# A change to a kernel

A Trainium2 kernel in raw Bass. Each change is traced through the code before it is run; then its result is given, and at the end why.

## The inputs

The reference program's inputs, by name, type and shape:

~~~text
x: float32 [4, 1024, 256]
ctx_768: float32 [4, 64, 192]
L0_xattn_Wq1: float32 [256, 1024]
L0_xattn_Wk1: float32 [256, 1024]
L0_xattn_Wv1: float32 [256, 1024]
L0_xattn_Wo1: float32 [1024, 256]
L0_xattn_bo1: float32 [256]
L0_xattn_Wq2: float32 [256, 1024]
L0_xattn_Wk2: float32 [192, 1024]
L0_xattn_Wv2: float32 [192, 1024]
L0_xattn_Wo2: float32 [1024, 256]
L0_xattn_bo2: float32 [256]
L0_xattn_Wp: float32 [256, 2048]
L0_xattn_bp: float32 [2048]
L0_xattn_W2: float32 [1024, 256]
L0_xattn_b2: float32 [256]
L0_xattn_g1: float32 [256]
L0_xattn_be1: float32 [256]
L0_xattn_g2: float32 [256]
L0_xattn_be2: float32 [256]
L0_xattn_g3: float32 [256]
L0_xattn_be3: float32 [256]
~~~

## The kernel

This version passes the check below. Parts that the changes do not touch are left out, as marked.

~~~python
from collections import namedtuple
from contextlib import ExitStack
import concourse.bass as bass
from concourse import mybir
from concourse.alu_op_type import AluOpType as ALU
F32 = mybir.dt.float32
F32R = mybir.dt.float32r
ACT = mybir.ActivationFunctionType
AX = mybir.AxisListType
PART = 128
BANK = 512
EPS = 1e-5
SEMAPHORES = """
    x_loaded0 x_loaded1 cols_loaded ctx_loaded wkv2_loaded0 wkv2_loaded1 wkv2_loaded2 wkv2_loaded3 wqk_loaded wv_loaded wq2_loaded wo2_loaded
    wo1_loaded rows_loaded bp_loaded keys2_stored values2_stored keys2_loaded values2_loaded wp_loaded w2_loaded
    xf_loaded0 xf_loaded1 xf_loaded2 xf_loaded3 x1_stored x2_stored y_stored
    const mask_made padded wqk_split wv_split ffn_split probs_added bias_added bias3_added scaled2 keys2_lo
    ctx_turned ctx_product wq2_turned keys2_product values2_product ln_turned qk_projected v_projected first_scored0 first_scored1
    max_turned scored attended summed out1_product scored2 turned2 out2_product up_product down_product
    ctx_copied keys2_v values2_v ln_stats ln_agg ln_rstd ln_rows ln_negated hT_full_v hT_lo split_lo row_max max_in
    sum_inverse oT_scaled x1_added x2_added soft_max soft_sub soft_sum soft_inverse p2T_v gated u_lo y_added
    ln_root ln_centred ln_rows_a hT_hi hT_full kv2_a wq2T_in keys2_a values2_a split_hi v_copied shift_in exponential oT_written sum_copied
    keys2_hi keys2_lo_v exp2_first exp2 p2T_a gelu u_hi values2_hi values2_lo
"""
Semaphores = namedtuple("Semaphores", SEMAPHORES.split())
class Waits:
    def __init__(self, engine):
        self.engine, self.seen = engine, {}
    def wait_ge(self, semaphore, value):
        if self.seen.get(semaphore.name, 0) < value:
            self.engine.wait_ge(semaphore, value)
            self.seen[semaphore.name] = value
def numbered(keys):
    return {key: i + 1 for i, key in enumerate(keys)}
def block_kernel(nc, x, ctx, Wq1, Wk1, Wv1, Wo1, bo1, Wq2, Wk2, Wv2, Wo2, bo2, Wp, bp, W2, b2,
                 g1, be1, g2, be2, g3, be3, out):
    B, N, DIM = x.shape
    M, CD = ctx.shape[1:]
    INNER = Wq1.shape[1]
    DH = 64
    HEADS = INNER // DH
    HB = HEADS // 2
    HA = HEADS // 4
    SCALE = DH ** -0.5
    FF = W2.shape[0]
    KT = DIM // PART
    PAIRS = HEADS // 2
    TILES = N // PART
    CHUNKS = N // BANK
    TPC = BANK // PART
    FT = FF // PART
    CREST = CD - PART
    NCH = B * CHUNKS
    GROUPS_B = PAIRS // 4
    GROUPS = B * GROUPS_B
    BC = PAIRS * CHUNKS
    NC = B * BC
    PRING = PAIRS + 1
    ARING = 3
    NT = B * TILES
    ROUNDS = NC * TILES
    TERMS = ((0, 0), (0, 1), (1, 0))
    FIRST = ((0, 0),)
    stack = ExitStack()
    with stack:
        def sb(name, shape, dt=F32):
            return stack.enter_context(nc.sbuf_tensor(name, shape, dt))
        def ps(name, shape):
            return stack.enter_context(nc.psum_tensor(name, shape, F32))
        def overlay(*specs):
            with ExitStack() as scope:
                return [scope.enter_context(nc.sbuf_tensor(n, [PART, *shape], dt)) for n, shape, dt in specs]
        ident = sb("ident", [PART, PART])
# ... lines 74 to 79 left out
        hT = sb("hT", [PART, 2, KT, N], F32R)
# ... lines 81 to 94 left out
        (oT, pT, vT, acc, qk1, sums, qk0, shift, maxima, raw_qk, wqk, raw_v, wv, wo1) = overlay(
            ("oT", [PRING, N], F32),
            ("pT", [TILES, 2, BANK], F32),
            ("vT", [TILES, BANK], F32),
            ("acc", [ARING, 2, BANK], F32),
            ("qk1", [4, N], F32R),
# ... lines 101 to 109 left out
        qk = (qk0, qk1)
# ... lines 111 to 121 left out
        QF = 2 * FF // 4
# ... lines 123 to 157 left out
            ("probs_kept", [N + PART], F32),
            ("u_full", [3, BANK], F32))
        uT = (uT0, uT1)
        xf = xres[:, :, :, :].rearrange("p a (c t) n -> p (a c) t n", t=TPC)
        SC = [ps(f"score{i}", [PART, 2 * BANK]) for i in range(2)]
        FS = ps("first_score", [PART, 2 * BANK])
        PX = ps("attn_project", [PART, 2 * BANK])
        banks = {"S0a": SC[0][:, 0:BANK], "S0b": SC[0][:, BANK:], "S1a": SC[1][:, 0:BANK],
                 "S1b": SC[1][:, BANK:], "T0": FS[:, 0:BANK], "T1": FS[:, BANK:], "PV": PX[:, 0:BANK], "PJ": PX[:, BANK:]}
        keys2_dram = nc.dram_tensor("keys2_all", (PART, B, KT * INNER), F32, kind="Internal").ap()
        values2_dram = nc.dram_tensor("values2_all", (PART, B // 2, PAIRS, 2, DIM), F32, kind="Internal").ap()
        x1_dram = nc.dram_tensor("x_middle1", (B - 1, PART, TILES, DIM), F32, kind="Internal").ap()
        x2_dram = nc.dram_tensor("x_middle2", (NCH // 2, PART, TPC, DIM), F32, kind="Internal").ap()
        s = Semaphores(*(stack.enter_context(nc.semaphore(name)) for name in Semaphores._fields))
        x_loaded = (s.x_loaded0, s.x_loaded1)
        wkv2_loaded = (s.wkv2_loaded0, s.wkv2_loaded1, s.wkv2_loaded2, s.wkv2_loaded3)
        first_scored = (s.first_scored0, s.first_scored1)
        xf_loaded = (s.xf_loaded0, s.xf_loaded1, s.xf_loaded2, s.xf_loaded3)
        block = stack.enter_context(nc.Block())
        ORDER = [0, B - 1, *range(1, B - 1)]
        FORDER = [(i + NCH // 2) % NCH for i in range(NCH)]
        TURNS = [(norm, i) for norm in (1, 2, 3) for i in range(NCH)]
        turn_of = {key: i for i, key in enumerate(TURNS)}
        ROWS_A = [(norm, i) for norm, i in TURNS if norm == 1 and i >= CHUNKS or norm == 2 and i < CHUNKS]
        rows_of_a, rows_of_v = numbered(ROWS_A), numbered(key for key in TURNS if key not in ROWS_A)
        def full_by_a(key, k):
            return key[0] == 1 and key[1] < CHUNKS or k == 0 and (key not in ROWS_A or key[1] % 2)
# ... lines 185 to 196 left out
        qk_of = numbered((P, u) for P in range(B * PAIRS) for u in (0, 2, 1, 3))
        def rows_there(key):
            return ((s.ln_rows_a, TPC * rows_of_a[key]) if key in rows_of_a
                    else (s.ln_rows, TPC * rows_of_v[key]))
        def turned_by(key, k=KT - 1):
            return KT * turn_of[key] + k + 1
        def xf_loads(n):
            return n // 4 + (1 if n % 4 < CHUNKS else 0) - (1 if n >= NCH else 0)
        def summed_by(C):
            return C // 2 + 1 if C < NC - 2 else NC // 2 + C - (NC - 2)
        def weights_of(P):
            c = (P % PAIRS) * PART
            return slice(c, c + PART)
        CTX_BANKS = ("S0a", "S0b", "S1a", "S1b", "PV", "PJ")
        def fold_banks(n):
            return CTX_BANKS[2 * n % 6], CTX_BANKS[2 * n % 6 + 1]
        PASS_BANKS = (("T0", "T1"), ("PV", "PJ"))
        def next_part(C, n):
            return C, n // CHUNKS, n % CHUNKS
        def passed(C, t, half, head):
            return 2 * TILES * C + 2 * (CHUNKS * t + half) + head + 1
        def next_norm(b, c):
            return (1, CHUNKS * (b + 1) + c) if b + 1 < B else (2, c)
        def slot(C):
            P, c = divmod(C, CHUNKS)
            (b, n), D = divmod(C, BC), C // (4 * CHUNKS)
            jobs = [("max", C + 1, "T1")] if C + 1 < NC else []
            between = []
            if n - BC + 4 in range(CHUNKS if b + 1 < B else 1):
                between += [("ln", next_norm(b, n - BC + 4), k) for k in range(KT)]
            if b and n in (1, 2):
                between += [("out1", b - 1, TPC * (n - 1) + t) for t in range(TPC)]
            if C % (4 * CHUNKS) == 4 * CHUNKS - 1 and D + 1 < GROUPS:
                between += [("v", D + 1, jt) for jt in range(TILES)]
            through = ("PV", "T0") if between and between[0][0] == "ln" else ("PV", "S0b", "S1a")
            jobs += [(*job, through[i % len(through)]) for i, job in enumerate(between)]
            after = P + 1 + c
            if after < B * PAIRS:
                jobs += [("qk", after, 1 - c, "S1b"), ("qk", after, 3 - c, "PJ")]
            return jobs
        def last_out1(i):
            return ("PJ", "PV")[(i + (i == 2)) % 2]
        def v_slot(D, jt):
            return jt
        @block.tensor
        def _(e):
            need = Waits(e)
            free = dict.fromkeys(banks, ((s.const, 0),))
            def bank_free(*names):
                for name in names:
                    for semaphore, value in free[name]:
                        need.wait_ge(semaphore, value)
            def turn_half(key, k, bank):
                need.wait_ge(*rows_there(key))
                need.wait_ge(s.const, 2)
                bank_free(bank)
                for j in range(TPC):
                    last = e.transpose(banks[bank][:, j * PART:(j + 1) * PART],
                                       xn[:, j, k * PART:(k + 1) * PART], ident[:, :])
                last.then_inc(s.ln_turned, 1)
                free[bank] = ((s.hT_lo, turned_by(key, k)),)
            def turn_norm(key, through=("T0", "T1")):
                for k, bank in enumerate(through):
                    turn_half(key, k, bank)
            def normed(key):
                need.wait_ge(s.hT_hi, turned_by(key))
                need.wait_ge(s.hT_lo, turned_by(key))
            def context_turn():
                for a in range(2):
                    for k, rows_k in ((0, PART), (1, CREST)):
                        bank = f"T{k}"
                        need.wait_ge(s.ctx_loaded, 16)
                        need.wait_ge(s.const, 2)
                        bank_free(bank)
                        e.transpose(banks[bank][0:rows_k, 0:PART], ctx_sb[:, a, k * PART:k * PART + rows_k],
                                    ident[:, :]).then_inc(s.ctx_turned, 1)
                        free[bank] = ((s.ctx_copied, 2 * a + k + 1),)
            def context_product(n):
# ... lines 275 to 285 left out
            def turn_wq2():
                for k in range(KT):
                    for h in range(PAIRS // 4):
# ... lines 289 to 291 left out
                        for j in range(4):
                            p = 4 * h + j
                            last = e.transpose(banks[bank][:, j * PART:(j + 1) * PART],
                                               wq2[:, k, p * PART:(p + 1) * PART], ident[:, :])
                        last.then_inc(s.wq2_turned, 1)
                        free[bank] = ((s.wq2T_in, 2 * k + h + 1),)
            def fold_keys(p):
# ... lines 299 to 301 left out
                for k in range(KT):
                    for head, bank in enumerate(fold_banks(p)):
                        r = slice(head * DH, (head + 1) * DH)
                        last = e.matmul(banks[bank][:, k * B * M:(k + 1) * B * M], wq2T[r, p, k * PART:(k + 1) * PART],
                                        kv2[r, 0, p, :], start=True, stop=True)
                last.then_inc(s.keys2_product, 1)
                for semaphore, bank in zip((s.keys2_v, s.keys2_a), fold_banks(p)):
                    free[bank] = ((semaphore, p + 1),)
            def fold_values(n):
                half, b2 = divmod(n, B // 2)
                need.wait_ge(s.wo2_loaded, 16)
                bank_free(*fold_banks(n + PAIRS))
                for o in range(2):
                    p = 2 * half + o
                    need.wait_ge(s.kv2_a, PAIRS + p + 1)
                    for head, bank in enumerate(fold_banks(n + PAIRS)):
                        r = slice(head * DH, (head + 1) * DH)
                        last = e.matmul(banks[bank][:, o * DIM:(o + 1) * DIM], kv2[r, 1, p, b2 * PART:(b2 + 1) * PART],
                                        wo2[r, p, :], start=True, stop=True)
                last.then_inc(s.values2_product, 1)
                for semaphore, bank in zip((s.values2_v, s.values2_a), fold_banks(n + PAIRS)):
                    free[bank] = ((semaphore, n + 1),)
            def project_qk(P, u, bank="PJ"):
                kind, c = (1 if u < 2 else 0), u % 2
                need.wait_ge(s.wqk_split, 2 * (P + 1))
                normed((1, P // PAIRS * CHUNKS + c))
                bank_free(bank)
                for i, (w, h) in enumerate(TERMS):
                    for k in range(KT):
                        last = e.matmul(banks[bank], wqk[:, P % 2, w, kind, k, :],
                                        hT[:, h, k, c * BANK:(c + 1) * BANK],
                                        start=(i == k == 0), stop=(i == 2 and k == KT - 1))
                last.then_inc(s.qk_projected, 1)
                free[bank] = ((s.split_lo, qk_of[P, u]),)
            def project_v(D, jt, bank="PJ"):
                need.wait_ge(s.wv_split, 2 * (D + 1))
                normed((1, D // GROUPS_B * CHUNKS + jt // TPC))
                bank_free(bank)
                for i, (h, w) in enumerate(TERMS):
                    for k in range(KT):
                        last = e.matmul(banks[bank], hT[:, h, k, jt * PART:(jt + 1) * PART], wv[:, w, k, :],
                                        start=(i == k == 0), stop=(i == 2 and k == KT - 1))
                last.then_inc(s.v_projected, 1)
                free[bank] = ((s.v_copied, TILES * D + jt + 1),)
            def first_score(C, t, half, head):
                P, c = C // CHUNKS, C % CHUNKS
                bank = PASS_BANKS[head][half]
                need.wait_ge(s.split_hi, qk_of[P, 2 + c])
                need.wait_ge(s.split_hi, qk_of[P, half])
                bank_free(bank)
                q0, r = c * BANK + t * PART, slice(head * DH, (head + 1) * DH)
                for m, (w, h) in enumerate(FIRST):
                    last = e.matmul(banks[bank], qk[P % 2][r, w, q0:q0 + PART],
                                    qk[P % 2][r, 2 + h, half * BANK:(half + 1) * BANK],
                                    start=(m == 0), stop=(m == len(FIRST) - 1))
                last.then_inc(first_scored[head], 1)
                free[bank] = ((s.row_max, passed(C, t, half, head)),)
            def turn_max(C, bank):
                need.wait_ge(s.max_in, C + 1)
                need.wait_ge(s.const, 2)
                bank_free(bank)
                e.transpose(banks[bank][:, 0:PART], maxima[:, :], ident[:, :]).then_inc(s.max_turned, 1)
                free[bank] = ((s.shift_in, C + 1),)
            def score(R, part, head):
                C, jt = R // TILES, R % TILES
                P, c = C // CHUNKS, C % CHUNKS
                bank, r = SC[R % 2][:, head * BANK:(head + 1) * BANK], slice(head * DH, (head + 1) * DH)
                if part < len(TERMS):
                    for u in (2 + c, jt // TPC):
                        need.wait_ge(s.split_hi, qk_of[P, u])
                        need.wait_ge(s.split_lo, qk_of[P, u])
                    if part == 0:
                        bank_free(f"S{R % 2}" + "ab"[head])
                    h, w = TERMS[part]
                    queries, keys = slice(c * BANK, (c + 1) * BANK), slice(jt * PART, (jt + 1) * PART)
                    e.matmul(bank, qk[P % 2][r, 2 + h, keys], qk[P % 2][r, w, queries], start=(part == 0), stop=False)
                else:
                    need.wait_ge(s.shift_in, C + 1)
                    need.wait_ge(s.const, 8)
                    e.matmul(bank, pick[r, :], shift[r, :], start=False, stop=True).then_inc(s.scored, 1)
                    free[f"S{R % 2}" + "ab"[head]] = ((s.exponential, R + 1),)
            def attend(R):
# ... lines 384 to 395 left out
                if jt == TILES - 1:
                    free[bank] = ((s.oT_written, C + 1),)
            def sum_keys(C, bank="PJ"):
                need.wait_ge(s.probs_added, (TILES - 1) * (C + 1))
                need.wait_ge(s.const, 5)
                bank_free(bank)
                for head in range(2):
                    last = e.matmul(banks[bank][head * DH:(head + 1) * DH, :], ones[:, :], acc[:, C % ARING, head, :],
                                    start=True, stop=True)
                last.then_inc(s.summed, 1)
                free[bank] = ((s.sum_copied, C + 1),)
            def sum_two(C, bank):
                need.wait_ge(s.probs_added, (TILES - 1) * (C + 2))
                need.wait_ge(s.const, 5)
                bank_free(bank)
                for o in range(2):
                    for head in range(2):
                        g = 2 * o + head
                        last = e.matmul(banks[bank][g * DH // 2:(g + 1) * DH // 2, :], ones[:, 0:DH // 2],
                                        acc[:, (C + o) % ARING, head, :], start=True, stop=True)
                last.then_inc(s.summed, 1)
                free[bank] = ((s.sum_copied, C + 2),)
            def out1(b, t, bank="PJ"):
                need.wait_ge(s.oT_scaled, BC * (b + 1) - (1 if t < TPC else 0))
                need.wait_ge(s.wo1_loaded, 16)
                bank_free(bank)
                for p in range(PAIRS):
                    last = e.matmul(banks[bank][:, 0:DIM], oT[:, (PAIRS * b + p) % PRING, t * PART:(t + 1) * PART],
                                    wo1[:, p, :], start=(p == 0), stop=(p == PAIRS - 1))
                last.then_inc(s.out1_product, 1)
                free[bank] = ((s.x1_added, TILES * b + t + 1),)
            def whole_array(jobs):
                for job in jobs:
                    if job[0] == "qk":
                        project_qk(*job[1:])
                    elif job[0] == "v":
                        project_v(*job[1:])
                    elif job[0] == "max":
                        turn_max(*job[1:])
                    elif job[0] == "out1":
                        out1(*job[1:])
                    else:
                        turn_half(*job[1:])
            def score2(i):
                j, half_n = i // TILES, i // TPC % 2
                for half in range(2):
                    bank = f"S{i % 2}" + "ab"[half]
                    normed((2, i // TPC))
                    need.wait_ge(s.keys2_hi, KT * (j + 1))
                    if j:
                        need.wait_ge(s.keys2_lo, KT * j)
                    else:
                        need.wait_ge(s.keys2_lo_v, KT)
                    bank_free(bank)
                    for n, (h, w) in enumerate(TERMS):
                        for k in range(KT):
                            last = e.matmul(banks[bank], hT[:, h, k, i % TILES * PART:(i % TILES + 1) * PART],
                                            keys_hl[j % 2][:, w, k, half * BANK:(half + 1) * BANK],
                                            start=(n == k == 0), stop=(n == 2 and k == KT - 1))
                    last.then_inc(s.scored2, 1)
                free[f"S{i % 2}a"] = ((s.exp2_first, i + 1),)
                free[f"S{i % 2}b"] = ((s.soft_sub, i + 1),)
# ... lines 458 to 528 left out
            turn_max(0, "T1")
            project_qk(1, 0, "S1a")
            project_qk(1, 2, "S1b")
            for C in range(NC):
                for jt in range(TILES):
                    for part in range(len(TERMS) + 1):
                        for head in range(2):
                            score(TILES * C + jt, part, head)
                    if C + 1 < NC:
                        for head in range(2):
                            first_score(*next_part(C + 1, jt), head)
                if C == NC - 1:
                    sum_keys(C - 1, "T0")
                elif C and C % 2 == 0:
                    sum_two(C - 2, "T0")
                for jt in range(TILES):
                    attend(TILES * C + jt)
                whole_array(slot(C))
            for i in range(NT + 3):
                if i >= NT:
# ... lines 549 to 572 left out
        def _(e):
            need = Waits(e)
            def ln_stats(src, mv_of, key):
                n, slot = stat_of[key], key[1] % TILES
                need.wait_ge(s.ln_agg, n - TILES if n > TILES else 0)
                e.bn_stats(stats[:, slot, :], src).then_inc(s.ln_stats, 1)
                need.wait_ge(s.ln_stats, n)
                e.bn_aggr(mv_of, stats[:, slot, :]).then_inc(s.ln_agg, 1)
            def stats1(b, t):
                need.wait_ge(x_loaded[b % 2], 16 * (b // 2 + 1))
                ln_stats(xres[:, b % 2, t, :], mv1[:, t, :], (1, TILES * b + t))
            def ln_inverse(rs, root):
                need.wait_ge(s.ln_root, root_of[root])
                e.reciprocal(rs, sd[:, 0:rs.shape[-1]]).then_inc(s.ln_rstd, 1)
            def negate_means(mv, b):
                need.wait_ge(s.ln_turned, KT * CHUNKS * b)
                e.tensor_scalar(negmean[:, :], mv, -1.0, None, ALU.mult).then_inc(s.ln_negated, 1)
            def ln_rows(key, root, src, mv, rs, slots=range(TPC)):
                need.wait_ge(s.ln_rstd, root)
                need.wait_ge(s.ln_turned, KT * turn_of[key])
                for j in slots:
                    e.tensor_scalar(xn[:, j, :], src(j), mv[:, j, 0:1], rs[:, j:j + 1],
                                    ALU.subtract, ALU.mult).then_inc(s.ln_rows, 1)
            def norm1(i):
                t0 = i * TPC
                ln_rows((1, i), root_of[1, 0], lambda j: xres[:, 0, t0 + j, :], mv1[:, t0:t0 + TPC], rs1[:, t0:t0 + TPC])
            def norm2(i, slots):
                t0 = TILES * ORDER[i // CHUNKS] + TPC * (i % CHUNKS)
                need.wait_ge(xf_loaded[i % 4], 16 * xf_loads(i))
                ln_rows((2, i), root2[i], lambda j: xf[:, i % 4, j, :], mv2[:, t0:t0 + TPC], rs2[:, t0:t0 + TPC], slots)
            def norm3(i, slots=range(TPC)):
                t0 = TPC * FORDER[i]
                need.wait_ge(xf_loaded[i % 4], 16 * xf_loads(NCH + i))
                ln_rows((3, i), root_of[3, int(t0 >= NT - TILES)], lambda j: xf[:, i % 4, j, :], mv3[:, t0:t0 + TPC],
                        rs3[:, t0:t0 + TPC], slots)
            def turn_half(key, k, bank):
                hi, lo = (hT[:, w, k, key[1] % 2 * BANK:(key[1] % 2 + 1) * BANK] for w in range(2))
                need.wait_ge(s.hT_hi, turned_by(key, k))
                if (key, k) in full_v:
                    need.wait_ge(s.cols_loaded, 96)
                    which = key[0] - 1
                    e.tensor_scalar(banks[bank], banks[bank], cols[:, 2 * which, k:k + 1],
                                    cols[:, 2 * which + 1, k:k + 1], ALU.mult, ALU.add).then_inc(s.hT_full_v, 1)
                    need.wait_ge(s.hT_full_v, full_v[key, k])
                else:
                    need.wait_ge(s.hT_full, full_a[key, k])
                e.tensor_tensor(lo, banks[bank], hi.bitcast(F32), ALU.subtract).then_inc(s.hT_lo, 1)
            def turn_norm(key, through=("T0", "T1")):
                for k, bank in enumerate(through):
                    turn_half(key, k, bank)
            def context_turn():
                bpt = PART // M
                for a in range(2):
                    for k, rows_k in ((0, PART), (1, CREST)):
                        need.wait_ge(s.ctx_turned, 2 * a + k + 1)
                        e.tensor_copy(ctxT[0:rows_k, k, a * bpt:(a + 1) * bpt, :],
                                      banks[f"T{k}"][0:rows_k, 0:PART].rearrange("p (b m) -> p b m", b=bpt)
                                      ).then_inc(s.ctx_copied, 1)
            def fold_keys(p):
                need.wait_ge(s.keys2_product, p + 1)
                need.wait_ge(s.ctx_product, 2 * PAIRS)
                e.tensor_scalar(keys2[:, :, :, p * PART:p * PART + DH],
                                banks[fold_banks(p)[0]].rearrange("p (k b m) -> p b k m", k=KT, b=B), SCALE, None, ALU.mult
                                ).then_inc(s.keys2_v, 1)
            def fold_values(n):
                half, b2 = divmod(n, B // 2)
                need.wait_ge(s.values2_product, n + 1)
                need.wait_ge(s.keys2_product, PAIRS)
                e.tensor_copy(values2[:, b2, 2 * half:2 * half + 2, 0, :],
                              banks[fold_banks(n + PAIRS)[0]].rearrange("p (o n) -> p o n", o=2)).then_inc(s.values2_v, 1)
            def split_qk(P, u, bank="PJ"):
                kind, c = (1 if u < 2 else 0), u % 2
                span = slice(c * BANK, (c + 1) * BANK)
                need.wait_ge(s.split_hi, qk_of[P, u])
                hi, lo = (qk[P % 2][:, 2 * kind + w, span] for w in range(2))
                e.scalar_tensor_tensor(lo, banks[bank], SCALE if kind == 0 else 1.0, hi.bitcast(F32),
                                       ALU.mult, ALU.subtract).then_inc(s.split_lo, 1)
            def row_max(C, t, half, head):
                need.wait_ge(first_scored[head], TILES * C + CHUNKS * t + half + 1)
                need.wait_ge(s.max_in, C)
                e.tensor_reduce(nmax[:, head, t, half:half + 1], banks[PASS_BANKS[head][half]], AX.X, ALU.max,
                                negate=True).then_inc(s.row_max, 1)
            def gather_max(C):
                need.wait_ge(s.row_max, passed(C, TPC - 1, CHUNKS - 1, 1))
                need.wait_ge(s.max_turned, C)
                need.wait_ge(s.const, 8)
                e.tensor_reduce(maxima[:, :].rearrange("p (h n) -> p h n", h=2)[:, :, 0:TPC], nmax[:, :, :, :], AX.X,
                                ALU.min).then_inc(s.max_in, 1)
            def make_shift(C, bank):
                need.wait_ge(s.max_turned, C + 1)
                need.wait_ge(s.mask_made, 1)
                need.wait_ge(s.scored, 2 * TILES * C)
                e.tensor_tensor(shift[:, :].rearrange("p (t n) -> p t n", t=TPC),
                                banks[bank][:, 0:PART].unsqueeze(1).to_broadcast([PART, TPC, PART]),
                                mask[:, :].unsqueeze(2).to_broadcast([PART, TPC, PART]), ALU.mult).then_inc(s.shift_in, 1)
            def invert_sums(C, halves=(0, 1)):
                part = slice(halves[0] * BANK // 2, (halves[-1] + 1) * BANK // 2)
                need.wait_ge(s.sum_copied, C + 1)
                e.reciprocal(sums[:, C % 2, part], sums[:, C % 2, part]).then_inc(s.sum_inverse, len(halves))
            def out1(b, t, bank="PJ"):
                need.wait_ge(s.out1_product, TILES * b + t + 1)
                need.wait_ge(s.bias_added, bias_of[1, TILES * b + t])
                e.tensor_tensor(xres[:, b % 2, t, :], banks[bank][:, 0:DIM], xres[:, b % 2, t, :], ALU.add
                                ).then_inc(s.x1_added, 1)
                need.wait_ge(s.x1_added, TILES * b + t + 1)
                ln_stats(xres[:, b % 2, t, :], mv2[:, TILES * b + t, :], (2, TILES * b + t))
            def whole_array(jobs):
                for job in jobs:
                    if job[0] == "qk":
                        split_qk(*job[1:])
                    elif job[0] == "out1":
                        out1(*job[1:])
                    elif job[0] == "max":
                        make_shift(*job[1:])
                    elif job[0] == "ln":
                        turn_half(*job[1:])
            def split_keys(k, half):
                hi, lo = (keys_hl[0][:, w, k, half * BANK:(half + 1) * BANK] for w in range(2))
                need.wait_ge(s.keys2_hi, k + 1)
                last = e.tensor_tensor(lo, lo.bitcast(F32), hi.bitcast(F32), ALU.subtract)
                if half:
                    last.then_inc(s.keys2_lo_v, 1)
            def soften2(i):
                P3 = probs[i % 3][:, :].rearrange("p (h m) -> p h m", h=HEADS)
                need.wait_ge(s.exp2, i + 1)
                e.tensor_reduce(lsum2[:, i % 2, HA:], P3[:, HA:], AX.X, ALU.add).then_inc(s.soft_sum, 1)
                need.wait_ge(s.soft_sum, i + 1)
                need.wait_ge(s.scaled2, max(i - 1, 0))
                e.reciprocal(rsum2[:, i % 2, :], lsum2[:, i % 2, :]).then_inc(s.soft_inverse, 1)
            def exponential2(i):
# ... lines 703 to 717 left out
            def turn2(i):
                need.wait_ge(s.attended, ROUNDS)
                need.wait_ge(s.summed, summed_by(NC - 1))
                need.wait_ge(s.out2_product, max(i - 2, 0))
                for half in range(2):
                    hi, lo = (part[:, 4 * half:4 * half + 4, :].rearrange("p j n -> p (j n)") for part in turned[i % 3])
                    need.wait_ge(s.p2T_a, 2 * i + half + 1)
                    e.tensor_tensor(lo, banks[f"T{half}"], hi.bitcast(F32), ALU.subtract).then_inc(s.p2T_v, 1)
            def out2(i):
                need.wait_ge(s.out2_product, i + 1)
                need.wait_ge(s.bias_added, bias_of[2, i])
                rows_of = xf[:, i // TPC % 4, i % TPC, :]
                e.tensor_tensor(rows_of, banks[("PJ", "PV")[i % 2]][:, 0:DIM], rows_of, ALU.add
                                ).then_inc(s.x2_added, 1)
                need.wait_ge(s.x2_added, i + 1)
                ln_stats(rows_of, mv3[:, i, :], (3, i))
# ... lines 734 to 746 left out
            def ffn_down(c, j):
                need.wait_ge(s.down_product, TPC * c + j + 1)
                need.wait_ge(s.bias3_added, c + 1)
                e.tensor_tensor(xf[:, c % 4, j, :], banks[("PV", "PJ")[j % 2]][:, 0:DIM], xf[:, c % 4, j, :],
                                ALU.add).then_inc(s.y_added, 1)
# ... lines 752 to 841 left out
        def _(e):
            need = Waits(e)
            def ln_root(var, root, stat):
                need.wait_ge(s.ln_agg, stat_of[stat])
                need.wait_ge(s.const, 3)
                need.wait_ge(s.ln_rstd, root_of[root] - 1)
                e.activation(sd[:, 0:var.shape[-1]], var, ACT.Sqrt, bias=eps[:, 0:1]).then_inc(s.ln_root, 1)
# ... lines 849 to 860 left out
            def norm1(i):
                b, t0 = i // CHUNKS, i % CHUNKS * TPC
                norm_rows((1, i), lambda j: xres[:, b % 2, t0 + j, :], rs1, t0)
            def norm2(i):
                t0 = TPC * i
                need.wait_ge(xf_loaded[i % 4], 16 * xf_loads(i))
                norm_rows((2, i), lambda j: xf[:, i % 4, j, :], rs2, t0)
# ... lines 868 to 882 left out
            def turn_half(key, k, bank):
                which, c = key[0] - 1, key[1] % 2
                g, b = cols[:, 2 * which, k:k + 1], cols[:, 2 * which + 1, k:k + 1]
                need.wait_ge(s.ln_turned, turned_by(key, k))
                need.wait_ge(s.cols_loaded, 96)
                hT_free(key)
                e.activation(hT[:, 0, k, c * BANK:(c + 1) * BANK], banks[bank], ACT.Identity, bias=b, scale=g
                             ).then_inc(s.hT_hi, 1)
                if (key, k) in full_a:
                    need.wait_ge(s.hT_hi, turned_by(key, k))
                    e.activation(banks[bank], banks[bank], ACT.Identity, bias=b, scale=g).then_inc(s.hT_full, 1)
            def turn_norm(key, through=("T0", "T1")):
                for k, bank in enumerate(through):
                    turn_half(key, k, bank)
            def context_product(n):
                need.wait_ge(s.ctx_product, n + 1)
                e.copy(kv2[:, n // PAIRS, n % PAIRS, :], banks[CTX_BANKS[n % 6]][:, 0:B * M]).then_inc(s.kv2_a, 1)
            def turn_wq2():
                for k in range(KT):
                    for h in range(PAIRS // 4):
                        need.wait_ge(s.wq2_turned, 2 * k + h + 1)
                        e.copy(wq2T[:, 4 * h:4 * h + 4, k * PART:(k + 1) * PART],
                               banks[("PV", "PJ")[h]].rearrange("p (j n) -> p j n", j=4)).then_inc(s.wq2T_in, 1)
            def fold_keys(p):
                need.wait_ge(s.keys2_product, p + 1)
                need.wait_ge(s.ctx_product, 2 * PAIRS)
                e.activation(keys2[:, :, :, p * PART + DH:(p + 1) * PART],
                             banks[fold_banks(p)[1]].rearrange("p (k b m) -> p b k m", k=KT, b=B), ACT.Copy, scale=SCALE
                             ).then_inc(s.keys2_a, 1)
            def fold_values(n):
                half, b2 = divmod(n, B // 2)
                need.wait_ge(s.values2_product, n + 1)
                need.wait_ge(s.keys2_product, PAIRS)
                e.copy(values2[:, b2, 2 * half:2 * half + 2, 1, :],
                       banks[fold_banks(n + PAIRS)[1]].rearrange("p (o n) -> p o n", o=2)).then_inc(s.values2_a, 1)
            def split_qk(P, u, bank="PJ"):
                kind, c = (1 if u < 2 else 0), u % 2
                need.wait_ge(s.qk_projected, qk_of[P, u])
                if P >= 2:
                    need.wait_ge(s.scored, 4 * TILES * (P - 1))
                e.activation(qk[P % 2][:, 2 * kind, c * BANK:(c + 1) * BANK], banks[bank], ACT.Copy,
                             scale=SCALE if kind == 0 else 1.0).then_inc(s.split_hi, 1)
            def copy_v(D, jt, bank="PJ"):
                n = TILES * D + jt
                need.wait_ge(s.v_projected, n + 1)
                need.wait_ge(s.values2_product, PAIRS // 2 * (B // 2))
                if D:
                    need.wait_ge(s.attended, (4 * CHUNKS * D - 1) * TILES + jt + 1)
                e.copy(vT[:, v_slot(D, jt), :], banks[bank]).then_inc(s.v_copied, 1)
            def exponential(R):
                jt = R % TILES
                need.wait_ge(s.scored, 2 * R + 2)
                need.wait_ge(s.keys2_stored, 16)
                if R >= TILES:
                    need.wait_ge(s.attended, R - TILES + 1)
                    need.wait_ge(s.probs_added, (TILES - 1) * (R // TILES - 1) + max(jt, 1))
                e.activation(pT[:, jt].rearrange("p h n -> p (h n)"), SC[R % 2][:, :], ACT.Exp
                             ).then_inc(s.exponential, 1)
            def write_oT(C):
                P, c = C // CHUNKS, C % CHUNKS
                need.wait_ge(s.attended, TILES * (C + 1))
                need.wait_ge(s.values2_stored, 16)
                if P >= PRING:
                    b = (P - PRING) // PAIRS
                    need.wait_ge(s.out1_product, TILES * b + TPC * (c + 1))
                e.copy(oT[:, P % PRING, c * BANK:(c + 1) * BANK], banks["S0a" if C + 1 < NC else "PV"]).then_inc(s.oT_written, 1)
            def copy_sums(C, bank="PJ"):
                need.wait_ge(s.summed, summed_by(C))
                need.wait_ge(s.oT_scaled, C - 1)
                e.copy(sums[:, C % 2, :], banks[bank]).then_inc(s.sum_copied, 1)
            def copy_two(C, bank):
                need.wait_ge(s.summed, summed_by(C))
                for o in range(2):
                    need.wait_ge(s.oT_scaled, max(C + o - 1, 0))
                    for r in range(4):
                        g = 2 * o + r // 2
                        last = e.copy(sums[r * DH // 2:(r + 1) * DH // 2, o, :],
                                      banks[bank][g * DH // 2:(g + 1) * DH // 2, :])
                    last.then_inc(s.sum_copied, 1)
            def whole_array(jobs):
                for job in jobs:
                    if job[0] == "qk":
                        split_qk(*job[1:])
                    elif job[0] == "v":
                        copy_v(*job[1:])
                    elif job[0] == "ln":
                        turn_half(*job[1:])
            def split_keys(j, k):
                hi, lo = (keys_hl[j % 2][:, w, k, :] for w in range(2))
                need.wait_ge(s.keys2_loaded, 16 * (j + 1))
                e.copy(hi, lo.bitcast(F32)).then_inc(s.keys2_hi, 1)
            def split_values(j, half):
                hi, lo = (part[:, 4 * half:4 * half + 4, :] for part in values[j % 2])
                need.wait_ge(s.values2_loaded, 32 * (j + 1))
                if j == 1:
                    need.wait_ge(s.out1_product, NT)
                e.copy(hi, lo.bitcast(F32)).then_inc(s.values2_hi, 1)
# ... lines 980 to 994 left out
            def turn2(i):
                need.wait_ge(s.out2_product, max(i - 2, 0))
                for half in range(2):
                    need.wait_ge(s.turned2, 2 * i + half + 1)
                    e.copy(turned[i % 3][0][:, 4 * half:4 * half + 4, :].rearrange("p j n -> p (j n)"),
                           banks[f"T{half}"]).then_inc(s.p2T_a, 1)
# ... lines 1001 to 1011 left out
            def fetch_table(function, n):
                need.wait_ge(s.const, 3)
                e.activation(fetched[:, n:n + 1], eps[:, 0:1], function)
# ... lines 1015 to 1085 left out
        def _(e):
            need = Waits(e)
            def split_weights(raw, hi, lo, semaphore, n):
                e.tensor_scalar(hi, raw, 1.0, 1.0, ALU.mult, ALU.mult).then_inc(semaphore, 1)
                need.wait_ge(semaphore, 2 * n + 1)
                e.tensor_tensor(lo, raw, hi.bitcast(F32), ALU.subtract).then_inc(semaphore, 1)
            def split_wqk(P):
                flat = "p i k n -> p (i k n)"
                need.wait_ge(s.wqk_loaded, 32 * (P + 1))
                need.wait_ge(s.qk_projected, 4 * (P - 1) if P >= 2 else 0)
                split_weights(raw_qk[:, :, :, :].rearrange(flat), wqk[:, P % 2, 0].rearrange(flat),
                              wqk[:, P % 2, 1].rearrange(flat), s.wqk_split, P)
            def split_wv(D):
                flat = "p k n -> p (k n)"
                need.wait_ge(s.wv_loaded, 16 * (D + 1))
                need.wait_ge(s.v_projected, TILES * D)
                split_weights(raw_v[:, :, :].rearrange(flat), wv[:, 0].rearrange(flat), wv[:, 1].rearrange(flat),
                              s.wv_split, D)
            def add_bias1(i):
                b, t0 = i // CHUNKS, i % CHUNKS * TPC
                for t in range(t0, t0 + TPC):
                    need.wait_ge(*rows_there((1, i)))
                    need.wait_ge(s.rows_loaded, 48)
                    e.tensor_tensor(xres[:, b % 2, t, :], xres[:, b % 2, t, :], rows[:, 0, :], ALU.add
                                    ).then_inc(s.bias_added, 1)
            def add_bias2(i, slots):
                for j in slots:
                    need.wait_ge(*rows_there((2, i)))
                    e.tensor_tensor(xf[:, i % 4, j, :], xf[:, i % 4, j, :], rows[:, 1, :], ALU.add
                                    ).then_inc(s.bias_added, 1)
            def add_bias3(i):
                need.wait_ge(*rows_there((3, i)))
                need.wait_ge(s.rows_loaded, 48)
                e.tensor_tensor(xf[:, i % 4], xf[:, i % 4], rows[:, 2:3, :].to_broadcast([PART, TPC, DIM]), ALU.add
                                ).then_inc(s.bias3_added, 1)
# ... lines 1121 to 1130 left out
            def scale_oT(C):
                there = oT[:, C // CHUNKS % PRING, C % CHUNKS * BANK:(C % CHUNKS + 1) * BANK]
                need.wait_ge(s.sum_inverse, 2 * (C + 1))
                need.wait_ge(s.oT_written, C + 1)
                e.tensor_tensor(there, there, sums[:, C % 2, :], ALU.mult).then_inc(s.oT_scaled, 1)
            def scale2(i):
                P3 = probs[i % 3][:, :].rearrange("p (h m) -> p h m", h=HEADS)
                need.wait_ge(s.soft_inverse, i + 1)
                e.tensor_tensor(P3, P3, rsum2[:, i % 2, :].unsqueeze(2).to_broadcast([PART, HEADS, M]), ALU.mult
                                ).then_inc(s.scaled2, 1)
            def split_keys(j, k, half):
                hi, lo = (keys_hl[j % 2][:, w, k, half * BANK:(half + 1) * BANK] for w in range(2))
                need.wait_ge(s.keys2_hi, KT * j + k + 1)
                last = e.tensor_tensor(lo, lo.bitcast(F32), hi.bitcast(F32), ALU.subtract)
                if half:
                    last.then_inc(s.keys2_lo, 1)
            def split_values(j, half):
                hi, lo = (part[:, 4 * half:4 * half + 4, :] for part in values[j % 2])
                need.wait_ge(s.values2_hi, 2 * j + half + 1)
                e.tensor_tensor(lo, lo.bitcast(F32), hi.bitcast(F32), ALU.subtract).then_inc(s.values2_lo, 1)
            def split_ffn(n):
                q, f4 = n // 2, FT // 4
                need.wait_ge(s.wp_loaded, 16 * 8)
                need.wait_ge(s.w2_loaded, 16)
                if n % 2:
                    part = slice(q * f4, (q + 1) * f4)
                    split_weights(w2_in[:, 1, part], w2[:, 0, part], w2[:, 1, part], s.ffn_split, n)
                else:
                    split_weights(wp_in[q][:, 1], wp[q][:, 0], wp[q][:, 1], s.ffn_split, n)
            FFN_SPLITS = [i for i in range(TILES + 6, NT) if i % TILES in (6, 7, 0)]
# ... lines 1161 to 1215 left out
            def load_x(b):
                e.dma_start(xres[:, b % 2], x[b].rearrange("(t p) d -> p t d", p=PART)).then_inc(x_loaded[b % 2], 16)
            def load_wqk(P):
                need.wait_ge(s.wqk_split, 2 * P)
                for i, w in enumerate((Wq1, Wk1)):
                    e.dma_start(raw_qk[:, i], w.rearrange("(k p) n -> p k n", p=PART)[:, :, weights_of(P)]
                                ).then_inc(s.wqk_loaded, 16)
            def load_wv(D):
                c = D % GROUPS_B * BANK
                need.wait_ge(s.wv_split, 2 * D)
                e.dma_start(raw_v[:, :, :], Wv1.rearrange("(k p) n -> p k n", p=PART)[:, :, c:c + BANK]
                            ).then_inc(s.wv_loaded, 16)
            def load_keys2(j):
                need.wait_ge(s.keys2_stored, 16)
                e.dma_start(keys_hl[j % 2][:, 1].bitcast(F32).rearrange("p k n -> p (k n)"),
                            keys2_dram[:, ORDER[j]]).then_inc(s.keys2_loaded, 16)
            def load_values2(j):
                b2, half = divmod(ORDER[j], 2)
                need.wait_ge(s.values2_stored, 16)
                need.wait_ge(s.values2_hi, 2 * j)
                for head in range(2):
                    e.dma_start(values[j % 2][1][head * DH:(head + 1) * DH, :, :].bitcast(F32),
                                values2_dram[half * M:(half + 1) * M, b2, :, head, :]).then_inc(s.values2_loaded, 16)
            def load_x1(i):
                b = ORDER[i // CHUNKS]
                need.wait_ge(s.x1_stored, 16 * (B - 1))
                e.dma_start(xf[:, i % 4], x1_dram[b, :, i % CHUNKS * TPC:(i % CHUNKS + 1) * TPC, :]
                            ).then_inc(xf_loaded[i % 4], 16)
# ... lines 1244 to 1333 left out
_NAMES = ["x", "ctx_768"] + ["L0_xattn_" + n for n in (
    "Wq1 Wk1 Wv1 Wo1 bo1 Wq2 Wk2 Wv2 Wo2 bo2 Wp bp W2 b2 g1 be1 g2 be2 g3 be3").split()]
def kernel(**inputs):
# ... lines 1337 to 1342 left out
    for name in _NAMES:
        a = np.ascontiguousarray(inputs[name])
        arrays[f"in_{name}"] = a
        args.append(nc.dram_tensor(f"in_{name}", a.shape, mb.dt.from_np(a.dtype), kind="ExternalInput").ap())
    shape = inputs["x"].shape
    args.append(nc.dram_tensor("out_x", shape, mb.dt.float32, kind="ExternalOutput").ap())
# ... lines 1349 to 1352 left out
~~~

## The check

Each version is built for the chip and then run in the instruction-level simulator with its race detector on. The run must end, and the outputs must be finite and agree with the reference within bounds. A version can fail by a data race, a semaphore race, a deadlock, NaN or inf, wrong values, a read of memory that it has not written, or a refusal by the build. The simulator fills memory that was never written with NaN and refuses most reads of bytes that still belong to an earlier tile.

## Change 1, to the kernel above

~~~diff
--- before.py
+++ after.py
@@ -15,7 +15,7 @@
     wo1_loaded rows_loaded bp_loaded keys2_stored values2_stored keys2_loaded values2_loaded wp_loaded w2_loaded
     xf_loaded0 xf_loaded1 xf_loaded2 xf_loaded3 x1_stored x2_stored y_stored
     const mask_made padded wqk_split wv_split ffn_split probs_added bias_added bias3_added scaled2 keys2_lo
-    ctx_turned ctx_product wq2_turned keys2_product values2_product ln_turned qk_projected v_projected first_scored0 first_scored1
+    ctx_turned ctx_product wq2_turned keys2_product values2_product ln_turned qk_projected half_projected v_projected first_scored0 first_scored1
     max_turned scored attended summed out1_product scored2 turned2 out2_product up_product down_product
     ctx_copied keys2_v values2_v ln_stats ln_agg ln_rstd ln_rows ln_negated hT_full_v hT_lo split_lo row_max max_in
     sum_inverse oT_scaled x1_added x2_added soft_max soft_sub soft_sum soft_inverse p2T_v gated u_lo y_added
@@ -164,6 +164,10 @@
         PX = ps("attn_project", [PART, 2 * BANK])
         banks = {"S0a": SC[0][:, 0:BANK], "S0b": SC[0][:, BANK:], "S1a": SC[1][:, 0:BANK],
                  "S1b": SC[1][:, BANK:], "T0": FS[:, 0:BANK], "T1": FS[:, BANK:], "PV": PX[:, 0:BANK], "PJ": PX[:, BANK:]}
+        HALF = BANK // 2
+        across = {"S1": SC[1][:, HALF:HALF + BANK], "PX": PX[:, HALF:HALF + BANK],
+                  "T": FS[:, BANK - DH:BANK + DH]}
+        both = {"S1": ("S1a", "S1b"), "PX": ("PV", "PJ"), "T": ("T0", "T1")}
         keys2_dram = nc.dram_tensor("keys2_all", (PART, B, KT * INNER), F32, kind="Internal").ap()
         values2_dram = nc.dram_tensor("values2_all", (PART, B // 2, PAIRS, 2, DIM), F32, kind="Internal").ap()
         x1_dram = nc.dram_tensor("x_middle1", (B - 1, PART, TILES, DIM), F32, kind="Internal").ap()
@@ -220,7 +224,6 @@
         def slot(C):
             P, c = divmod(C, CHUNKS)
             (b, n), D = divmod(C, BC), C // (4 * CHUNKS)
-            jobs = [("max", C + 1, "T1")] if C + 1 < NC else []
             between = []
             if n - BC + 4 in range(CHUNKS if b + 1 < B else 1):
                 between += [("ln", next_norm(b, n - BC + 4), k) for k in range(KT)]
@@ -229,11 +232,16 @@
             if C % (4 * CHUNKS) == 4 * CHUNKS - 1 and D + 1 < GROUPS:
                 between += [("v", D + 1, jt) for jt in range(TILES)]
             through = ("PV", "T0") if between and between[0][0] == "ln" else ("PV", "S0b", "S1a")
+            jobs = [("max", C + 1, "T1" if between else "T")] if C + 1 < NC else []
             jobs += [(*job, through[i % len(through)]) for i, job in enumerate(between)]
             after = P + 1 + c
             if after < B * PAIRS:
-                jobs += [("qk", after, 1 - c, "S1b"), ("qk", after, 3 - c, "PJ")]
+                jobs += [("qk", after, 1 - c, "S1b" if between else "PX"), ("qk", after, 3 - c, "PJ" if between else "S1")]
             return jobs
+        def by_rows(C):
+            return slot(C) and slot(C)[0][-1] == "T"
+        half_of = {job[1:3]: 2 * (i + 1) for i, job in enumerate(
+            job for C in range(NC) for job in slot(C) if job[0] == "qk" and job[-1] in both)}
         def last_out1(i):
             return ("PJ", "PV")[(i + (i == 2)) % 2]
         def v_slot(D, jt):
@@ -321,6 +329,27 @@
                 last.then_inc(s.values2_product, 1)
                 for semaphore, bank in zip((s.values2_v, s.values2_a), fold_banks(n + PAIRS)):
                     free[bank] = ((semaphore, n + 1),)
+            def project_qk_rows(P, u, pair, turn):
+                kind, c = (1 if u < 2 else 0), u % 2
+                need.wait_ge(s.wqk_split, 2 * (P + 1))
+                normed((1, P // PAIRS * CHUNKS + c))
+                if turn:
+                    need.wait_ge(s.half_projected, half_of[P, u])
+                else:
+                    bank_free(*both[pair])
+                for i, (w, h) in enumerate(TERMS):
+                    for k in range(KT):
+                        for g in range(2):
+                            r, part = slice(g * DH, (g + 1) * DH), (g + turn) % 2 * HALF
+                            last = e.matmul(across[pair][:, part:part + HALF], wqk[r, P % 2, w, kind, k, :],
+                                            hT[r, h, k, c * BANK + part:c * BANK + part + HALF],
+                                            start=(i == k == turn == 0), stop=(i == 2 and k == KT - 1 and turn == 1))
+                            if i == 2 and k == KT - 1 and not turn:
+                                last.then_inc(s.half_projected, 1)
+                if turn:
+                    last.then_inc(s.qk_projected, 1)
+                    for bank in both[pair]:
+                        free[bank] = ((s.split_lo, qk_of[P, u]),)
             def project_qk(P, u, bank="PJ"):
                 kind, c = (1 if u < 2 else 0), u % 2
                 need.wait_ge(s.wqk_split, 2 * (P + 1))
@@ -362,6 +391,16 @@
                 bank_free(bank)
                 e.transpose(banks[bank][:, 0:PART], maxima[:, :], ident[:, :]).then_inc(s.max_turned, 1)
                 free[bank] = ((s.shift_in, C + 1),)
+            def turn_max_rows(C):
+                need.wait_ge(s.max_in, C + 1)
+                need.wait_ge(s.const, 2)
+                bank_free(*both["T"])
+                for g in range(2):
+                    r = slice(g * DH, (g + 1) * DH)
+                    last = e.transpose(across["T"][:, r], maxima[r, :], ident[r, r])
+                last.then_inc(s.max_turned, 1)
+                for bank in both["T"]:
+                    free[bank] = ((s.shift_in, C + 1),)
             def score(R, part, head):
                 C, jt = R // TILES, R % TILES
                 P, c = C // CHUNKS, C % CHUNKS
@@ -426,16 +465,23 @@
                 free[bank] = ((s.x1_added, TILES * b + t + 1),)
             def whole_array(jobs):
                 for job in jobs:
-                    if job[0] == "qk":
+                    if job[0] == "qk" and job[-1] in both:
+                        project_qk_rows(*job[1:], 0)
+                    elif job[0] == "qk":
                         project_qk(*job[1:])
                     elif job[0] == "v":
                         project_v(*job[1:])
+                    elif job[0] == "max" and job[-1] in both:
+                        turn_max_rows(job[1])
                     elif job[0] == "max":
                         turn_max(*job[1:])
                     elif job[0] == "out1":
                         out1(*job[1:])
                     else:
                         turn_half(*job[1:])
+                for job in jobs:
+                    if job[0] == "qk" and job[-1] in both:
+                        project_qk_rows(*job[1:], 1)
             def score2(i):
                 j, half_n = i // TILES, i // TPC % 2
                 for half in range(2):
@@ -535,8 +581,10 @@
                         for head in range(2):
                             score(TILES * C + jt, part, head)
                     if C + 1 < NC:
-                        for head in range(2):
-                            first_score(*next_part(C + 1, jt), head)
+                        early = C > 0 and by_rows(C - 1)
+                        for part in {0: (0, 1), 1: ()}.get(jt, (jt,)) if early else (jt,):
+                            for head in range(2):
+                                first_score(*next_part(C + 1, part), head)
                 if C == NC - 1:
                     sum_keys(C - 1, "T0")
                 elif C and C % 2 == 0:
@@ -645,7 +693,8 @@
                 span = slice(c * BANK, (c + 1) * BANK)
                 need.wait_ge(s.split_hi, qk_of[P, u])
                 hi, lo = (qk[P % 2][:, 2 * kind + w, span] for w in range(2))
-                e.scalar_tensor_tensor(lo, banks[bank], SCALE if kind == 0 else 1.0, hi.bitcast(F32),
+                e.scalar_tensor_tensor(lo, across[bank] if bank in both else banks[bank], SCALE if kind == 0 else 1.0,
+                                       hi.bitcast(F32),
                                        ALU.mult, ALU.subtract).then_inc(s.split_lo, 1)
             def row_max(C, t, half, head):
                 need.wait_ge(first_scored[head], TILES * C + CHUNKS * t + half + 1)
@@ -663,7 +712,8 @@
                 need.wait_ge(s.mask_made, 1)
                 need.wait_ge(s.scored, 2 * TILES * C)
                 e.tensor_tensor(shift[:, :].rearrange("p (t n) -> p t n", t=TPC),
-                                banks[bank][:, 0:PART].unsqueeze(1).to_broadcast([PART, TPC, PART]),
+                                (across[bank] if bank in both else banks[bank])[:, 0:PART].unsqueeze(1).to_broadcast(
+                                    [PART, TPC, PART]),
                                 mask[:, :].unsqueeze(2).to_broadcast([PART, TPC, PART]), ALU.mult).then_inc(s.shift_in, 1)
             def invert_sums(C, halves=(0, 1)):
                 part = slice(halves[0] * BANK // 2, (halves[-1] + 1) * BANK // 2)
@@ -920,7 +970,8 @@
                 need.wait_ge(s.qk_projected, qk_of[P, u])
                 if P >= 2:
                     need.wait_ge(s.scored, 4 * TILES * (P - 1))
-                e.activation(qk[P % 2][:, 2 * kind, c * BANK:(c + 1) * BANK], banks[bank], ACT.Copy,
+                e.activation(qk[P % 2][:, 2 * kind, c * BANK:(c + 1) * BANK],
+                             across[bank] if bank in both else banks[bank], ACT.Copy,
                              scale=SCALE if kind == 0 else 1.0).then_inc(s.split_hi, 1)
             def copy_v(D, jt, bank="PJ"):
                 n = TILES * D + jt
~~~

### Trace

1. The hunks in order:
- SEMAPHORES gains `half_projected`.
- `across` adds 512-column views of SC[1] and PX at columns 256:768, and a 128-column view of FS at 448:576. `both` maps each view to its two banks.
- `slot` sends the max job to "T" and the two qk jobs to "PX" and "S1" when `between` is empty. `by_rows` and `half_of` are new.
- `project_qk_rows` does a projection as K=64 row halves in two turns.
- `turn_max_rows` transposes `maxima` as two 64-row halves.
- Tensor `whole_array` dispatches turn 0 and then, after all jobs, turn 1.
- The main loop may issue `first_score` parts 0 and 1 together at jt=0.
- Vector `split_qk` and `make_shift`, and Scalar `split_qk`, read `across[bank]`.

2. Sizes follow from BANK=512 and PART=128. `PASS_BANKS` has two halves and `next_part` covers TILES parts, which fits CHUNKS=2, TPC=4, TILES=8. HALF is 256. `across["PX"]` columns 0:256 are PV 256:511, and columns 256:512 are PJ 0:255. Each matmul writes `part:part + HALF` with part 0 or 256, so each output stays inside one bank. In the T view, columns 0:64 are T0 448:511 and 64:128 are T1 0:63. No PE instruction crosses a bank.

3. Is the product complete? In turn 0, g=0 (rows 0:64) writes part 0 and g=1 writes part 256. In turn 1, `(g + turn) % 2` gives g=0 part 256 and g=1 part 0. Each output half receives both row halves, three TERMS and every k. The moving slice `c * BANK + part` matches the output columns, and `wqk[r, ...]` and `hT[r, ...]` share partitions. The sum is the K=128 sum in another order.

4. Do the start flags destroy a partial sum? `start=(i == k == turn == 0)` is true once for g=0 in PV and once for g=1 in PJ. The Trainium skill's PSUM page says that the first flag clears a whole bank over the written quadrants. Each bank holds one group, so one clear per bank is right. Between the turns only the other pair is written, so the bits survive, and turn 1 adds.

5. Can two row tiles meet in one bank? In turn 0, rows 0:64 own PV and rows 64:128 own PJ; turn 1 swaps them. The PSUM page calls simultaneous writes from different row tiles into one bank an error. The line between them is `need.wait_ge(s.half_projected, half_of[P, u])`. For the first slot using rows, job A has `half_of`=2 and job B has 4. Turn 0 of A increments once for each g on the last k of i=2, and B does likewise.

6. Can B's increments meet A's wait at 2? The increments are issued as A g0, A g1, B g0, B g1. The tensor page of the Trainium skill states that MATMULs start and complete in program order, row tiles included, so a count of 2 means both of A. B waits for 4. Later slots continue the numbering, since `half_of` enumerates the slots in the same order as execution. The last value is at most 2 per row job, and nothing clears it. The only incrementer is the tensor queue, so the suspicion is answered.

7. Order of `qk_projected`: turn 1 walks the jobs in list order, (after, 1-c) then (after, 3-c). For c=1 this is u=0,2 and for c=0 it is u=1,3, matching `qk_of` order (0, 2, 1, 3). `qk_projected` rises only in turn 1, after every read of `wqk` and `hT`, so `split_wqk`'s wait on `4 * (P - 1)` still covers both turns. `hT_free` is left out.

8. Bank reuse. Turn 0 calls `bank_free(*both[pair])`. PV and PJ carry `row_max` from `first_score` of C+1; S1a and S1b carry `exponential` of the last odd round. Afterwards both carry `split_lo`, whose instruction follows `split_hi` through `need.wait_ge(s.split_hi, qk_of[P, u])`. Thus both readers are finished before `first_score` writes PV or `score` at jt=1 writes S1. The readers access different bank pairs when Scalar has moved on to S1.

9. `turn_max_rows`: input `maxima[r, :]` is [64, 128], `ident[r, r]` is a 64 by 64 identity, and output is [128, 64] at columns r. Together the halves form the same 128 by 128 transpose. Row tile 0 writes T0 and row tile 1 writes T1. T0 may last hold `sum_two`; `bank_free(*both["T"])` then waits for `sum_copied`. The single `max_turned` increment is on the second transpose, which completes after the first by the order in step 6. `make_shift` reads exactly those 128 columns, and both banks are released by `shift_in`.

10. The early parts. For jt=0 the dictionary gives (0, 1), for jt=1 it gives (), then (2,) to (7,): all eight, once, in order. The `first_scored` counts `TILES * C + CHUNKS * t + half + 1` keep their meaning. Part 0 uses T0 and PV; part 1 uses T1 and PJ, so they do not displace each other. For C=1, part 1 of C+1=2 needs `qk_of[1, 1]`, projected in slot(0); for C=2, C+1=3 needs P=1 operands, projected in slot(0) or earlier. The operands exist.

11. Could the moved banks deadlock? Part 0 now needs `shift_in` and the first split; part 1 needs that same first split; `score` at jt=1 needs the second. Is any of these held behind an exponential of jt=1? The older code already made that score wait for the first split through S1b. Scalar `whole_array` performs the splits in one loop, so the second follows the first without an exponential inside it. `split_qk` waits for `scored` at `4 * TILES * (P - 1)`: in slot(1), P=2 asks for 32, which chunks 0 and 1 supply. Slot(2), also P=2, asks for the same 32. Vector `make_shift` for chunk C asks for 16*C, already issued. The outer Vector and Scalar loops are left out, so their placement is not confirmed, but no printed line closes a cycle.

12. Mixed slots: with `between` non-empty, the names fall back to "T1", "S1b" and "PJ" and the old paths. `by_rows` is false for them, and for the empty last slot. Slots holding only a max job use T safely. Scalar and Vector read PSUM as fp32 and write SBUF, which is legal; `exponential` also reads two adjoining banks in one instruction.

13. No fault is found. The riskiest access is turn 1 writing the bank that the other row tile wrote in turn 0; the `half_projected` wait orders it, with in-order matmul completion making the count exact. The residual risk is the unprinted engine loops around the slots. The forecast is that the version passes.

Verdict before the run: it passes the check (chance of passing: 82 in 100).

### Result

The version passed the check. It also gave the right result on a Trainium2 chip.

## Why change 1 passed

A near version failed with a data race:

~~~text
PsumBankConflict: PSUM bank conflict (core 0): PE WRITE(attn_project) and the earlier PE WRITE(attn_project) both use PSUM bank 7, partitions 0-31, and nothing orders them: the earlier instruction is PE instruction #333 and engine PE is only synchronized with PE instructions through #313. PSUM collision: two Tensor Engine matmuls from different row tiles (stationary operands at SBUF partitions 64 and 0, tiling mode 64x128) write the same PSUM bank quadrant (partitions 0-127 and 0-127) without ordering. The PE array runs different row tiles of one tiling mode concurrently; on trn2 this is NRT error 1004 (PSUM_COLLISION) at 4 or more fp32 columns per matmul and silently wrong sums at 1-2 colum [cut]
~~~

From that version to this one:

~~~diff
--- before.py
+++ after.py
@@ -16,5 +16,5 @@
     xf_loaded0 xf_loaded1 xf_loaded2 xf_loaded3 x1_stored x2_stored y_stored
     const mask_made padded wqk_split wv_split ffn_split probs_added bias_added bias3_added scaled2 keys2_lo
-    ctx_turned ctx_product wq2_turned keys2_product values2_product ln_turned qk_projected v_projected first_scored0 first_scored1
+    ctx_turned ctx_product wq2_turned keys2_product values2_product ln_turned qk_projected half_projected v_projected first_scored0 first_scored1
     max_turned scored attended summed out1_product scored2 turned2 out2_product up_product down_product
     ctx_copied keys2_v values2_v ln_stats ln_agg ln_rstd ln_rows ln_negated hT_full_v hT_lo split_lo row_max max_in
@@ -241,4 +241,6 @@
         def by_rows(C):
             return slot(C) and slot(C)[0][-1] == "T"
+        half_of = {job[1:3]: 2 * (i + 1) for i, job in enumerate(
+            job for C in range(NC) for job in slot(C) if job[0] == "qk" and job[-1] in both)}
         def last_out1(i):
             return ("PJ", "PV")[(i + (i == 2)) % 2]
@@ -328,20 +330,25 @@
                 for semaphore, bank in zip((s.values2_v, s.values2_a), fold_banks(n + PAIRS)):
                     free[bank] = ((semaphore, n + 1),)
-            def project_qk_rows(P, u, pair):
+            def project_qk_rows(P, u, pair, turn):
                 kind, c = (1 if u < 2 else 0), u % 2
                 need.wait_ge(s.wqk_split, 2 * (P + 1))
                 normed((1, P // PAIRS * CHUNKS + c))
-                bank_free(*both[pair])
+                if turn:
+                    need.wait_ge(s.half_projected, half_of[P, u])
+                else:
+                    bank_free(*both[pair])
                 for i, (w, h) in enumerate(TERMS):
                     for k in range(KT):
-                        for turn in range(2):
-                            for g in range(2):
-                                r, part = slice(g * DH, (g + 1) * DH), (g + turn) % 2 * HALF
-                                last = e.matmul(across[pair][:, part:part + HALF], wqk[r, P % 2, w, kind, k, :],
-                                                hT[r, h, k, c * BANK + part:c * BANK + part + HALF],
-                                                start=(i == k == turn == 0), stop=(i == 2 and k == KT - 1 and turn == 1))
-                last.then_inc(s.qk_projected, 1)
-                for bank in both[pair]:
-                    free[bank] = ((s.split_lo, qk_of[P, u]),)
+                        for g in range(2):
+                            r, part = slice(g * DH, (g + 1) * DH), (g + turn) % 2 * HALF
+                            last = e.matmul(across[pair][:, part:part + HALF], wqk[r, P % 2, w, kind, k, :],
+                                            hT[r, h, k, c * BANK + part:c * BANK + part + HALF],
+                                            start=(i == k == turn == 0), stop=(i == 2 and k == KT - 1 and turn == 1))
+                            if i == 2 and k == KT - 1 and not turn:
+                                last.then_inc(s.half_projected, 1)
+                if turn:
+                    last.then_inc(s.qk_projected, 1)
+                    for bank in both[pair]:
+                        free[bank] = ((s.split_lo, qk_of[P, u]),)
             def project_qk(P, u, bank="PJ"):
                 kind, c = (1 if u < 2 else 0), u % 2
@@ -460,5 +467,5 @@
                 for job in jobs:
                     if job[0] == "qk" and job[-1] in both:
-                        project_qk_rows(*job[1:])
+                        project_qk_rows(*job[1:], 0)
                     elif job[0] == "qk":
                         project_qk(*job[1:])
@@ -473,4 +480,7 @@
                     else:
                         turn_half(*job[1:])
+                for job in jobs:
+                    if job[0] == "qk" and job[-1] in both:
+                        project_qk_rows(*job[1:], 1)
             def score2(i):
                 j, half_n = i // TILES, i // TPC % 2
~~~

The riskiest place is turn 1 of `project_qk_rows`. In turn 0, rows 0 to 63 write columns 0:256 of the view "PX" (bank PV) and rows 64 to 127 write columns 256:512 (bank PJ). Turn 1 swaps them, so each bank gets a write from the other row tile. The rule comes from the PSUM page of the Trainium skill and from the message: different row tiles of one tiling mode must not write one PSUM bank quadrant unordered.

What orders the swap is `need.wait_ge(s.half_projected, half_of[P, u])`. It is fed by one increment on the last turn-0 matmul of each row tile. The counts are 2 for the first job and 4 for the second, and the second job's turn 0 fills the time between.

The near version ran `for turn in range(2)` inside the k loop, with no wait between the turns. Its message names PE writes to `attn_project`, bank 7, with stationary operands at partitions 64 and 0. The earlier write is PE instruction #333, while PE is synchronized only through #313. The pair is likely turn 0, g=1 and turn 1, g=0, both writing PJ.

Each bank gets one start matmul, so turn 1 adds to what turn 0 left. This version was also right on the chip. The near version's behaviour there is not run.

The trace in hindsight. The forecast was right. Steps 4 to 6 decided it: one start per bank, the row-tile swap, and the counts 2 and 4 on `half_projected`. Recounted: step 10's order (0, 1), (), (2,) to (7,) covers eight parts once; in step 11 slots 1 and 2 both ask `scored` for 32, which is two chunks of 16.

Step 7 left `hT_free` open, and step 11 left the outer Vector and Scalar loops open. The passing run settles that no deadlock, and no race the checker sees, arises there. The chip run settles only that its result was right.

To carry over. When a matmul is split into row tiles of one tiling mode that later swap PSUM banks, check for a wait or an explicit drain on the TensorE queue between one row tile's last write to a bank and the other's first; if it is a wait, its count must cover that last write, and where one wait serves both banks, as here, both tiles' last writes.
